# A change to a kernel

A Trainium2 kernel in raw Bass. Each change is traced through the code before it is run; then its result is given, and at the end why.

## The inputs

From the reference program:

~~~python
kernel_name = 'mk_decoder_postln_d2_seqx_r8_d26d7b'
~~~

The reference program's inputs, by name, type and shape:

~~~text
x: float32 [8, 256, 256]
ctx_2048: float32 [8, 64, 256]
L0_attn_in_proj_w: float32 [10272, 256]
L0_attn_conv_w: float32 [6144, 1, 4]
L0_attn_conv_b: float32 [6144]
L0_attn_dt_bias: float32 [32]
L0_attn_A_log: float32 [32]
L0_attn_D: float32 [32]
L0_attn_norm_w: float32 [4096]
L0_attn_out_proj_w: float32 [256, 4096]
L0_xattn_Wq: float32 [256, 256]
L0_xattn_bq: float32 [256]
L0_xattn_Wkv: float32 [256, 512]
L0_xattn_bkv: float32 [512]
L0_xattn_Wp: float32 [256, 256]
L0_xattn_bp: float32 [256]
L0_ffn_gate_w: float32 [704, 256]
L0_ffn_up_w: float32 [704, 256]
L0_ffn_down_w: float32 [256, 704]
L0_ffn_gate_s: float32 [704]
L0_ffn_up_s: float32 [704]
L0_ffn_down_s: float32 [256]
L1_attn_w_norm: float32 [256]
L1_attn_w_qkv: float32 [384, 256]
L1_attn_w_out: float32 [256, 256]
L1_xattn_Wq: float32 [256, 256]
L1_xattn_Wk: float32 [256, 256]
L1_xattn_Wv: float32 [256, 256]
L1_ffn_gate_w: float32 [64, 256]
L1_ffn_w_gate_up: float32 [64, 352, 256]
L1_ffn_w_down: float32 [64, 256, 176]
L1_ffn_ws_gate_up: float32 [704, 256]
L1_ffn_ws_down: float32 [256, 352]
~~~

## The kernel

This version passes the check below. Parts that the changes do not touch are left out, as marked.

~~~python
from contextlib import ExitStack
import numpy as np
import concourse.bass as bass
import concourse.mybir as mybir
F32 = mybir.dt.float32
BF16 = mybir.dt.bfloat16
ALU = mybir.AluOpType
ACT = mybir.ActivationFunctionType
AX = mybir.AxisListType
P = 128
E = 256
KE = E // P
B, S = 8, 256
T = B * S
NT = T // P
# ... lines 16 to 18 left out
I = H * HP
# ... lines 20 to 24 left out
class Resident:
    def __init__(self, nc, ctx):
        def sb(name, shape, dt):
            return ctx.enter_context(nc.sbuf_tensor(name, shape, dt))
        self.x = sb("x_rows", [P, NT, E], F32)
        self.xT = sb("x_cols", [P, KE, T], F32)
        self.ident = sb("ident", [P, P], F32)
        self.identb = sb("identb", [P, P], BF16)
        self.ones = sb("ones", [P, P], F32)
        self.norm_sems = [ctx.enter_context(nc.semaphore(f"norm_{name}"))
# ... lines 35 to 38 left out
        loaded = ctx.enter_context(nc.semaphore("setup_loaded"))
        filled = ctx.enter_context(nc.semaphore("setup_filled"))
        block = ctx.enter_context(nc.Block())
        @block.sync
        def _(sp):
            sp.dma_start(r.xT[:], a["xT"].rearrange("(k p) t -> p k t", p=P)).then_inc(loaded, 16)
            sp.dma_start(r.x[:], a["x"].rearrange("(n p) e -> p n e", p=P)).then_inc(loaded, 16)
            sp.wait_ge(loaded, 32)
        @block.gpsimd
        def _(pool):
            pool.memset(r.ident[:], 0.0)
            pool.memset(r.ones[:], 1.0)
            pool.memset(r.mhalf[:], -0.5).then_inc(filled, 1)
            pool.wait_ge(filled, 1)
            pool.affine_select(out=r.ident[:], in_=r.ident[:], compare_op=ALU.not_equal, fill=1.0,
                               base=0, pattern=[[-1, P]], channel_multiplier=1).then_inc(filled, 1)
        @block.vector
        def _(dve):
            dve.wait_ge(filled, 2)
            dve.tensor_copy(r.identb[:], r.ident[:])
def mamba_stage(nc, a, r):
    with ExitStack() as ctx:
        def sb(name, shape, dt=F32):
            return ctx.enter_context(nc.sbuf_tensor(name, shape, dt))
        def sem(name):
            return ctx.enter_context(nc.semaphore(name))
# ... lines 65 to 70 left out
def mamba_dt(nc, a, r, cum_rows, dtc):
    with ExitStack() as ctx:
        def sb(name, shape, dt=F32):
            return ctx.enter_context(nc.sbuf_tensor(name, shape, dt))
        def sem(name):
            return ctx.enter_context(nc.semaphore(name))
# ... lines 77 to 82 left out
        ones = sb("dt_ones", [H, S])
        ps = [ctx.enter_context(nc.psum_tensor(f"ps_dt{i}", [P, 512], F32)) for i in range(4)]
        pt = [ctx.enter_context(nc.psum_tensor(f"ps_dtt{i}", [P, 8, 2 * H], F32)) for i in range(2)]
        loaded = sem("dt_loaded")
# ... lines 87 to 91 left out
        summed = sem("dt_summed")
        turned = sem("dt_turned")
        stored = sem("dt_stored")
        block = ctx.enter_context(nc.Block())
        @block.sync
        def _(sp):
            sp.dma_start(wdt[:], a["w_dt"].rearrange("(k p) h -> p k h", p=P)).then_inc(loaded, 16)
            sp.dma_start(hpar[:], a["dt_par"]).then_inc(loaded, 16)
            sp.wait_ge(summed, 1)
            sp.dma_start(cum_rows, both[H:2 * H, :]).then_inc(stored, 16)
            sp.wait_ge(stored, 16)
# ... lines 103 to 116 left out
        def _(act):
            act.wait_ge(loaded, 32)
            act.activation(aneg[:], hpar[:, 1:2], ACT.Exp).then_inc(acted, 1)
            act.wait_ge(biased, 1)
            act.activation(mag[:], mag[:], ACT.Exp, scale=-1.0)
            act.drain()
            act.activation(mag[:], mag[:], ACT.Ln, bias=1.0).then_inc(softp, 1)
# ... lines 124 to 147 left out
    for back in range(1, CK):
        if back > 1:
            dve.drain()
        ins = dve.scalar_tensor_tensor(out=out[:, :, back:S], in0=src[:, :, 0:S - back],
                                       scalar=par[:, at + CK - 1 - back:at + CK - back],
                                       in1=out[:, :, back:S], op0=ALU.mult, op1=ALU.add)
    return ins
def mamba_bc(nc, a, r, cb):
    with ExitStack() as ctx:
        def sb(name, shape, dt=F32):
            return ctx.enter_context(nc.sbuf_tensor(name, shape, dt))
        def sem(name):
            return ctx.enter_context(nc.semaphore(name))
        BC = 2
        w = [sb(f"bc_w{i}", [P, KE, BC, N]) for i in range(2)]
        par = [sb(f"bc_par{i}", [P, BC, NPAR]) for i in range(2)]
# ... lines 164 to 168 left out
        loaded = [sem(f"bc_loaded{i}") for i in range(2)]
# ... lines 170 to 173 left out
        silued = sem("bc_silued")
        crossed = sem("bc_crossed")
        kept = sem("bc_kept")
        block = ctx.enter_context(nc.Block())
# ... lines 178 to 189 left out
        def _(pool):
            pool.memset(mask[:], 1.0).then_inc(masked, 1)
            pool.wait_ge(masked, 1)
            for n, at in enumerate((0, S)):
                pool.affine_select(out=mask[:, at:at + P], in_=mask[:, at:at + P], compare_op=ALU.is_ge,
                                   fill=0.0, base=0, pattern=[[1, P]], channel_multiplier=-1).then_inc(masked, 1)
# ... lines 196 to 255 left out
        def sb(name, shape, dt=F32):
            return ctx.enter_context(nc.sbuf_tensor(name, shape, dt))
        def psum(name, shape):
            return ctx.enter_context(nc.psum_tensor(name, shape, F32))
        def sem(name):
            return ctx.enter_context(nc.semaphore(name))
# ... lines 262 to 264 left out
        par = [sb(f"h_par{i}", [P, HG, NPAR]) for i in range(2)]
# ... lines 266 to 281 left out
        py = [psum(f"ps_y{i}", [P, 512]) for i in range(2)]
        po = psum("ps_o", [P, TPB, E])
        pss = psum("ps_ss", [P, 512])
        loaded = [sem(f"h_loaded{i}") for i in range(2)]
# ... lines 286 to 291 left out
        gated = sem("h_gated")
        convolved = sem("h_convolved")
        silued = sem("h_silued")
        turned = sem("h_turned")
        weighed = sem("h_weighed")
        scanned = sem("h_scanned")
        finished = sem("h_finished")
        squared = sem("h_squared")
        outed = sem("h_outed")
        vared = sem("h_vared")
        rooted = sem("h_rooted")
        added = sem("h_added")
        block = ctx.enter_context(nc.Block())
        def loops(eng, body, group=None):
# ... lines 306 to 319 left out
            def body(g, g2, pg, b):
                sp.wait_ge(selected, g * B + b)
                sp.dma_start(cumb[:], cum_rows[bass.ds(g * HG, HG), bass.ds(b * S, S)].partition_broadcast(P)).then_inc(cums, 16)
# ... lines 323 to 474 left out
def norm_stage(nc, a, r, index, out=None):
    tag = f"norm{index}"
    U = 4
    with ExitStack() as ctx:
        def sb(name, shape, dt=F32):
            return ctx.enter_context(nc.sbuf_tensor(f"{tag}_{name}", shape, dt))
# ... lines 481 to 484 left out
        pt = [ctx.enter_context(nc.psum_tensor(f"{tag}_pt{k}", [P, U * P], F32)) for k in range(KE)]
        varied, rooted, normed, turned, kept, stored = r.norm_sems
        block = ctx.enter_context(nc.Block())
# ... lines 488 to 506 left out
        def _(pool):
            with pool.Fori(0, TURNS) as i:
                pool.wait_ge(varied, at + i + 1)
                pool.tensor_tensor(rstd[:], mv[:, :, 1], r.mhalf[:, 0:U], ALU.pow).then_inc(rooted, 1)
# ... lines 511 to 538 left out
XH, XD = 16, E // 16
M = B * 64
KM = M // P
QS = 64
ROUND = 1.5 * 2.0 ** 23
# ... lines 544 to 554 left out
        def sb(name, shape, dt=F32):
            return ctx.enter_context(nc.sbuf_tensor(name, shape, dt))
# ... lines 557 to 566 left out
        def sb(name, shape, dt=F32):
            return ctx.enter_context(nc.sbuf_tensor("xc_" + name, shape, dt))
        def psum(name, shape, dt=F32):
            return ctx.enter_context(nc.psum_tensor("xc_" + name, shape, dt))
        def sem(name):
            return ctx.enter_context(nc.semaphore("xc_" + name))
# ... lines 573 to 588 left out
        loaded = sem("loaded")
        multiplied = sem("multiplied")
        split = sem("split")
        turned = sem("turned")
        freed = sem("freed")
        block = ctx.enter_context(nc.Block())
# ... lines 595 to 673 left out
def xattn0_queries(nc, a, r, keysT, vals, wq, wp, bq, bp):
    with ExitStack() as ctx:
        def sb(name, shape, dt=F32):
            return ctx.enter_context(nc.sbuf_tensor("xq_" + name, shape, dt))
        def psum(name, shape, dt=F32):
            return ctx.enter_context(nc.psum_tensor("xq_" + name, shape, dt))
        def sem(name):
            return ctx.enter_context(nc.semaphore("xq_" + name))
# ... lines 682 to 692 left out
        ex = [sb(f"ex{i}", [P, M]) for i in range(2)]
        pr = [sb(f"pr{i}", [P, M], BF16) for i in range(2)]
# ... lines 695 to 701 left out
        po = [psum(f"po{u}", [P, 512]) for u in range(TPB)]
        cleared = sem("cleared")
        fetched = sem("fetched")
# ... lines 705 to 718 left out
        outed = sem("outed")
        added = sem("added")
        block = ctx.enter_context(nc.Block())
        @block.gpsimd
        def _(pool):
            pool.memset(qparts[:], 0.0).then_inc(cleared, 1)
# ... lines 725 to 752 left out
                def turn(m):
                    pe.wait_ge(rounded, TH * b + m + 1)
                    pe.wait_ge(pkept, TH * b + m - 1 if m >= 2 else TH * b)
                    for c in range(KM):
                        mm = pe.transpose(pa[m % 2][:, c * P:(c + 1) * P], pr[m % 2][:, c * P:(c + 1) * P], r.identb[:])
                    mm.then_inc(pturned, 1)
# ... lines 759 to 812 left out
        def _(dve):
            dve.wait_ge(cleared, 1)
            with dve.Fori(0, B) as b:
# ... lines 816 to 856 left out
                for u in range(TPB):
                    row = r.x[:, bass.ds(b * TPB + u, 1), :].rearrange("p a e -> p (a e)")
                    dve.tensor_tensor(row, row, bp[:], ALU.add)
FI = 704
FT = -(-FI // P)
def ffn0_stage(nc, a, r):
    C = 512
    with ExitStack() as ctx:
        def sb(name, shape, dt=F32):
            return ctx.enter_context(nc.sbuf_tensor("fa_" + name, shape, dt))
        def psum(name, shape, dt=F32):
            return ctx.enter_context(nc.psum_tensor("f0_" + name, shape, dt))
        def sem(name):
            return ctx.enter_context(nc.semaphore("f0_" + name))
        wg = sb("wg", [P, KE, FT * P])
        wu = sb("wu", [P, KE, FT * P])
        wd = sb("wd", [P, FT, E])
        scl = sb("scl", [P, 2, FT])
        dscl = sb("dscl", [P, E])
        sg = [sb(f"sg{i}", [P, C]) for i in range(2)]
        hid = sb("hid", [P, FT, C])
        pg = [psum(f"pg{i}", [P, C]) for i in range(2)]
        pu = [psum(f"pu{i}", [P, C]) for i in range(2)]
        po = [psum(f"po{i}", [P, 512]) for i in range(2)]
        loaded = sem("loaded")
        scaled = sem("scaled")
        gated = sem("gated")
        silued = sem("silued")
        hidden = sem("hidden")
        outed = sem("outed")
        added = sem("added")
        block = ctx.enter_context(nc.Block())
        @block.sync
        def _(sp):
            sp.dma_start(wg[:], a["f0_wg"].rearrange("(k p) f -> p k f", p=P)).then_inc(loaded, 16)
            sp.dma_start(wu[:], a["f0_wu"].rearrange("(k p) f -> p k f", p=P)).then_inc(loaded, 16)
            sp.dma_start(wd[:], a["f0_wd"].rearrange("(f p) e -> p f e", p=P)).then_inc(loaded, 16)
            sp.dma_start(scl[:], a["f0_scl"]).then_inc(loaded, 16)
            sp.dma_start(dscl[:], a["f0_sd"].partition_broadcast(P)).then_inc(loaded, 16)
# ... lines 896 to 923 left out
        def _(dve):
            dve.wait_ge(loaded, 80)
            dve.tensor_tensor(wd[:], wd[:], dscl[:, None, :].to_broadcast([P, FT, E]), ALU.mult).then_inc(scaled, 1)
            with dve.Fori(0, T // C) as c:
# ... lines 928 to 932 left out
                for t in range(C // P):
                    dve.wait_ge(outed, (C // P) * c + t + 1)
                    row = r.x[:, bass.ds(c * (C // P) + t, 1), :].rearrange("p a e -> p (a e)")
# ... lines 936 to 945 left out
        def sb(name, shape, dt=F32):
            return ctx.enter_context(nc.sbuf_tensor("a1_" + name, shape, dt))
# ... lines 948 to 952 left out
def attn1_weights(nc, a, r, wqkv, wout, wscale):
    with ExitStack() as ctx:
        def sb(name, shape, dt=F32):
            return ctx.enter_context(nc.sbuf_tensor("aw_" + name, shape, dt))
        def sem(name):
            return ctx.enter_context(nc.semaphore("aw_" + name))
# ... lines 959 to 962 left out
        loaded = sem("loaded")
        summed = sem("summed")
        spread = sem("spread")
        block = ctx.enter_context(nc.Block())
        @block.sync
        def _(sp):
            for dst, name in zip(raw, ("a1_wqkv", "a1_wout")):
                sp.dma_start(dst[:], a[name].rearrange("(k p) f -> p k f", p=P)).then_inc(loaded, 16)
        @block.tensor
        def _(pe):
            pe.wait_ge(summed, 1)
            pe.matmul(ps[:, 0:2], r.ones[:], sums[:], start=True, stop=True).then_inc(spread, 1)
        @block.vector
        def _(dve):
            dve.wait_ge(loaded, 32)
            for n, w in enumerate(raw):
                ins = dve.tensor_reduce(sums[:, n:n + 1], w[:], AX.XY, ALU.add, apply_absolute_value=True)
# ... lines 980 to 1007 left out
def attn1_tokens(nc, a, r, wqkv, wout, wscale):
    with ExitStack() as ctx:
        def sb(name, shape, dt=F32):
            return ctx.enter_context(nc.sbuf_tensor("at_" + name, shape, dt))
        def psum(name, shape, dt=F32):
            return ctx.enter_context(nc.psum_tensor("at_" + name, shape, dt))
        def sem(name):
            return ctx.enter_context(nc.semaphore("at_" + name))
# ... lines 1016 to 1038 left out
        sc = [sb(f"sc{i}", [P, 512]) for i in range(2)]
        ex = [sb(f"ex{i}", [P, 512]) for i in range(2)]
# ... lines 1041 to 1046 left out
        po = [psum(f"po{u}", [P, 512]) for u in range(TPB)]
        loaded = sem("loaded")
# ... lines 1049 to 1056 left out
        split = sem("split")
# ... lines 1058 to 1065 left out
        outed = sem("outed")
        added = sem("added")
        block = ctx.enter_context(nc.Block())
# ... lines 1069 to 1071 left out
        BANKS = [("k", u, 0) for u in range(TPB)] + [("q", u, n) for u in range(TPB) for n in range(2)]
        NB = len(BANKS)
        @block.sync
        def _(sp):
            sp.dma_start(wnorm[:], a["a1_norm"].partition_broadcast(P)).then_inc(loaded, 16)
            sp.dma_start(cos[:], a["a1_cos"]).then_inc(loaded, 16)
            sp.dma_start(sin[:], a["a1_sin"]).then_inc(loaded, 16)
        @block.gpsimd
        def _(pool):
# ... lines 1081 to 1085 left out
            pool.affine_select(out=causal[:], in_=causal[:], compare_op=ALU.is_ge, fill=NEG, base=0,
                               pattern=[[-1, P]], channel_multiplier=1).then_inc(cleared, 1)
# ... lines 1088 to 1091 left out
        def _(pe):
            pe.wait_ge(cleared, 2)
            with pe.Fori(0, B) as b:
# ... lines 1095 to 1133 left out
                def turn(m):
                    pe.wait_ge(expd, NI * b + m + 1)
                    pe.wait_ge(ekept, NI * b + m - 1 if m >= 2 else NI * b)
                    for i in range(4):
                        mm = pe.transpose(pt[m % 2][:, i * P:(i + 1) * P], ex[m % 2][:, i * P:(i + 1) * P], r.ident[:])
                    mm.then_inc(eturned, 1)
# ... lines 1140 to 1164 left out
        def _(act):
            with act.Fori(0, B) as b:
# ... lines 1167 to 1171 left out
                for u in range(TPB):
                    ins = act.activation(sqs[:, u, :], r.x[:, bass.ds(b * TPB + u, 1), :].rearrange("p a e -> p (a e)"),
# ... lines 1174 to 1192 left out
        def _(dve):
            dve.wait_ge(loaded, 48)
            dve.wait_ge(cleared, 2)
            with dve.Fori(0, B) as b:
# ... lines 1197 to 1265 left out
                for u in range(TPB):
                    row = r.x[:, bass.ds(b * TPB + u, 1), :].rearrange("p a e -> p (a e)")
                    ins = dve.scalar_tensor_tensor(out=row, in0=pab[1][:, u * E:(u + 1) * E], scalar=amax[:, u:u + 1], in1=row,
# ... lines 1269 to 1271 left out
BM = 64
# ... lines 1273 to 1277 left out
        def sb(name, shape, dt=F32):
            return ctx.enter_context(nc.sbuf_tensor("xs_" + name, shape, dt))
# ... lines 1280 to 1284 left out
def xattn1_context(nc, a, r, keysT, vals, wq):
    with ExitStack() as ctx:
        def sb(name, shape, dt=F32):
            return ctx.enter_context(nc.sbuf_tensor("xe_" + name, shape, dt))
        def sem(name):
            return ctx.enter_context(nc.semaphore("xe_" + name))
        ctx2 = sb("ctx2", [P, KE, B, 2, BM])
# ... lines 1292 to 1298 left out
        pk = [ctx.enter_context(nc.psum_tensor(f"xe_pk{b}", [P, 2, E], F32)) for b in range(4)]
        pt = [ctx.enter_context(nc.psum_tensor(f"xe_pt{i}", [P, PACKS, BM], F32)) for i in range(2)]
        loaded = sem("loaded")
# ... lines 1302 to 1309 left out
        block = ctx.enter_context(nc.Block())
        @block.sync
        def _(sp):
            ctxT = a["ctxT"].rearrange("(k p) (b m) -> p k b m", p=P, m=BM)
            for k in range(KE):
                for i in range(2):
                    sp.dma_start(ctx2[:, k, :, i, :], ctxT[:, k]).then_inc(loaded, 16)
# ... lines 1317 to 1319 left out
        def _(pool):
            pool.memset(kpad[:], 0.0)
            pool.memset(half[:], -0.5)
            pool.memset(vals[:], 1.0).then_inc(cleared, 1)
            pool.wait_ge(squared, 1)
            pool.tensor_tensor(rs[:], ss[:], half[:], ALU.pow).then_inc(rooted, 1)
# ... lines 1326 to 1345 left out
        def _(act):
            for b in range(B):
                act.wait_ge(turned, b + 1)
                act.activation(keysT[:, b, :, :], pt[b % 2][:], ACT.Copy).then_inc(kept, 1)
        @block.vector
        def _(dve):
            dve.wait_ge(cleared, 1)
            dve.wait_ge(projected, 1)
            for c in range(4):
                ins = dve.tensor_copy(kk[:, 2 * c:2 * c + 2].rearrange("p b h d -> p b (h d)"), pk[c][:])
            ins.then_inc(emptied, 1)
# ... lines 1357 to 1361 left out
            dve.tensor_scalar(ss[:], ss[:], 1.0 / BD, RMS_EPS, ALU.mult, ALU.add).then_inc(squared, 1)
# ... lines 1363 to 1372 left out
def xattn1_queries(nc, a, r, keysT, vals, wq):
    with ExitStack() as ctx:
        def sb(name, shape, dt=F32):
            return ctx.enter_context(nc.sbuf_tensor("xr_" + name, shape, dt))
        def psum(name, shape, dt=F32):
            return ctx.enter_context(nc.psum_tensor("xr_" + name, shape, dt))
        def sem(name):
            return ctx.enter_context(nc.semaphore("xr_" + name))
# ... lines 1381 to 1391 left out
        ex = [sb(f"ex{i}", [P, 2 * S]) for i in range(2)]
# ... lines 1393 to 1397 left out
        po = [[psum(f"po{u}{i}", [P, 512]) for i in range(2)] for u in range(TPB)]
        cleared = sem("cleared")
        fetched = sem("fetched")
# ... lines 1401 to 1409 left out
        added = sem("added")
        block = ctx.enter_context(nc.Block())
# ... lines 1412 to 1415 left out
        def _(pool):
            pool.memset(qpad[:], 0.0).then_inc(cleared, 1)
            with pool.Fori(0, B) as b:
                pool.wait_ge(squared, b + 1)
                pool.tensor_tensor(rs[:], ss[:], r.mhalf[:, 0:TH], ALU.pow).then_inc(rooted, 1)
        @block.tensor
        def _(pe):
            with pe.Fori(0, B) as b:
                pe.wait_ge(fetched, b + 1)
                pe.wait_ge(added, b)
# ... lines 1426 to 1467 left out
        def _(act):
            with act.Fori(0, B) as b:
# ... lines 1470 to 1472 left out
                act.activation(va[:], vals[:, bass.ds(b, 1)].rearrange("p a h d -> p (a h) d"), ACT.Copy).then_inc(fetched, 1)
                for n in range(NQ):
                    act.wait_ge(qturned, NQ * b + n + 1)
                    act.activation(qT[:, 2 * n:2 * n + 2, :], pt[:], ACT.Copy).then_inc(qkept, 1)
                for m in range(NI):
                    act.wait_ge(scored, NI * b + m + 1)
                    act.wait_ge(mixed, NI * b + m - 1 if m >= 2 else NI * b)
                    act.activation(ex[m % 2][:], ps[m % 2][:], ACT.Exp, scale=float(BD) ** -0.5).then_inc(expd, 1)
        @block.vector
        def _(dve):
            dve.wait_ge(cleared, 1)
            with dve.Fori(0, B) as b:
# ... lines 1485 to 1491 left out
                dve.tensor_scalar(ss[:], ss[:], 1.0 / BD, RMS_EPS, ALU.mult, ALU.add).then_inc(squared, 1)
                dve.wait_ge(rooted, b + 1)
                dve.tensor_tensor(qpad[:, :, :, 0:BD].rearrange("p u h d -> p (u h) d"), q[:].rearrange("p u (h d) -> p (u h) d", d=BD),
                                  rs[:, :, None].to_broadcast([P, TH, BD]), ALU.mult).then_inc(normed, 1)
                dve.wait_ge(mixed, NI * b + NI)
                for u in range(TPB):
                    for hf in range(2):
                        pv = po[u][hf][:, 0:BH * VW].rearrange("p (n w) -> p n w", w=2 * 4 * VW)[:, :, hf * 4 * VW:(hf + 1) * 4 * VW]
                        pv = pv.rearrange("p n (h d) -> p n h d", d=VW)
                        dn = den[:, u, :].rearrange("p (n h) -> p n h", h=8)[:, :, 4 * hf:4 * hf + 4]
                        dve.reciprocal(dn, pv[:, :, :, BD])
                        dve.drain()
                        ov = o[:, u].rearrange("p (n h) d -> p n h d", h=8)[:, :, 4 * hf:4 * hf + 4, :]
                        dve.tensor_tensor(ov, pv[:, :, :, 0:BD], dn[:, :, :, None].to_broadcast([P, BH // 8, 4, BD]), ALU.mult)
                dve.drain()
                rows = r.x[:, bass.ds(b * TPB, TPB), :]
                dve.tensor_tensor(rows, rows, o[:].rearrange("p u h d -> p u (h d)"), ALU.add).then_inc(added, 1)
FE = 176
NE, TOPK = 64, 6
# ... lines 1511 to 1517 stand in the diff
        def sb(name, shape, dt=F32):
            return ctx.enter_context(nc.sbuf_tensor("ro_" + name, shape, dt))
        def sem(name):
            return ctx.enter_context(nc.semaphore("ro_" + name))
        PADC = 2
        wg = sb("wg", [P, KE, NE])
        lg = sb("lg", [P, C])
        top = sb("top", [P, U])
        sc = sb("sc", [P, U, NE + PADC])
        ex = sb("ex", [P, U, NE])
# ... lines 1528 to 1533 stand in the diff
        cleared = sem("cleared")
        multiplied = sem("multiplied")
        kept = sem("kept")
        turned = sem("turned")
        shifted = sem("shifted")
        expd = sem("expd")
        block = ctx.enter_context(nc.Block())
        @block.sync
        def _(sp):
            sp.dma_start(wg[:], a["moe_gate"].rearrange("(k p) f -> p k f", p=P)).then_inc(loaded, 16)
        @block.tensor
        def _(pe):
            pe.wait_ge(loaded, 16)
            with pe.Fori(0, T // C) as i:
                for k in range(KE):
                    mm = pe.matmul(pl[0:NE, :], wg[:, k, :], r.xT[:, k, bass.ds(i * C, C)], start=(k == 0), stop=(k == KE - 1))
# ... lines 1550 to 1556 left out
        def _(act):
            act.wait_ge(cleared, 1)
            with act.Fori(0, T // C) as i:
                act.wait_ge(multiplied, i + 1)
                act.activation(lg[0:NE, :], pl[0:NE, :], ACT.Copy).then_inc(kept, 1)
                act.wait_ge(shifted, i + 1)
                act.activation(ex[:], ex[:], ACT.Exp).then_inc(expd, 1)
        @block.vector
        def _(dve):
            dve.memset(sc[:, :, NE:NE + 1], -1.0)
            dve.memset(sc[:, :, NE + 1:NE + 2], -2.0)
            dve.memset(lg[:], 0.0).then_inc(cleared, 1)
            with dve.Fori(0, T // C) as i:
                dve.wait_ge(turned, i + 1)
                dve.tensor_reduce(top[:], pt[:, :, 0:NE], AX.X, ALU.max)
                dve.drain()
                dve.tensor_tensor(ex[:], pt[:, :, 0:NE], top[:, :, None].to_broadcast([P, U, NE]), ALU.subtract).then_inc(shifted, 1)
                dve.wait_ge(expd, i + 1)
                dve.tensor_reduce(tot[:], ex[:], AX.X, ALU.add)
                dve.drain()
                dve.reciprocal(tot[:], tot[:])
                dve.drain()
                dve.tensor_tensor(sc[:, :, 0:NE], ex[:], tot[:, :, None].to_broadcast([P, U, NE]), ALU.mult)
                dve.drain()
                for u in range(U):
                    dve.max(best[:, u, :], sc[:, u, :])
                dve.drain()
                dve.memset(best[:, :, TOPK:TOPK + 1], -1.0)
# ... lines 1585 to 1609 stand in the diff
        def psum(name, shape, dt=F32):
# ... lines 1611 to 1694 stand in the diff
        setup_stage(nc, a, r)
        for n, stage in enumerate((mamba_stage, xattn0_stage, ffn0_stage, attn1_stage, xattn1_stage, moe_stage)):
            stage(nc, a, r)
            norm_stage(nc, a, r, n, out if n == 5 else None)
def padded(w, shape):
    z = np.zeros(shape, w.dtype)
    z[tuple(slice(0, n) for n in w.shape)] = w
    return z
def layouts(i):
    o = {}
    x = i["x"].reshape(T, E)
    o["x"], o["xT"] = x, x.T
    w = i["L0_attn_in_proj_w"]
    gate, wx, wb, wc, wdt = np.split(w, [I, 2 * I, 2 * I + G * N, 2 * I + 2 * G * N])
    o["w_dt"] = wdt.T
# ... lines 1710 to 1756 left out
~~~

## The check

Each version is built for the chip and then run in the instruction-level simulator with its race detector on. The run must end, and the outputs must be finite and agree with the reference within bounds. A version can fail by a data race, a semaphore race, a deadlock, NaN or inf, wrong values, a read of memory that it has not written, or a refusal by the build. The simulator fills memory that was never written with NaN and refuses most reads of bytes that still belong to an earlier tile.

## Change 1, to the kernel above

~~~diff
--- before.py
+++ after.py
@@ -1511,7 +1511,9 @@
 FR = FE - P
 FSH = 2 * FE
 SLOT_EPS = 1e-20
-def router_stage(nc, a, r, comb):
+GONE = -5.0
+SLOTS = 2 * P
+def router_stage(nc, a, r, comb, chosen):
     C = 512
     U = C // P
     with ExitStack() as ctx:
@@ -1528,6 +1530,7 @@
         tot = sb("tot", [P, U])
         best = sb("best", [P, U, 8])
         rest = sb("rest", [P, U, NE + PADC])
+        pick = sb("pick", [P, U, NE])
         pl = ctx.enter_context(nc.psum_tensor("ro_pl", [P, C], F32))
         pt = ctx.enter_context(nc.psum_tensor("ro_pt", [P, U, P], F32))
         loaded = sem("loaded")
@@ -1585,25 +1588,133 @@
                 dve.memset(best[:, :, TOPK + 1:TOPK + 2], -2.0)
                 dve.drain()
                 for u in range(U):
-                    dve.match_replace(rest[:, u, :], best[:, u, :], sc[:, u, :], 0.0)
+                    dve.match_replace(rest[:, u, :], best[:, u, :], sc[:, u, :], GONE)
                 dve.tensor_reduce(top[:], best[:, :, 0:TOPK], AX.X, ALU.add)
                 dve.drain()
                 dve.tensor_scalar(top[:], top[:], SLOT_EPS, None, ALU.add)
-                dve.tensor_tensor(ex[:], sc[:, :, 0:NE], rest[:, :, 0:NE], ALU.subtract)
-                dve.drain()
+                dve.tensor_scalar(pick[:], rest[:, :, 0:NE], GONE, None, ALU.is_equal)
+                dve.drain()
+                dve.tensor_copy(chosen[:, bass.ds(i * U, U), :], pick[:])
+                dve.tensor_tensor(ex[:], sc[:, :, 0:NE], pick[:], ALU.mult)
                 dve.reciprocal(top[:], top[:])
                 dve.drain()
                 dve.tensor_tensor(comb[:, bass.ds(i * U, U), :], ex[:], top[:, :, None].to_broadcast([P, U, NE]), ALU.mult)
                 dve.drain()
 def moe_stage(nc, a, r):
     with ExitStack() as ctx:
-        comb = ctx.enter_context(nc.sbuf_tensor("comb", [P, NT, NE + 2], F32))
-        router_stage(nc, a, r, comb[:, :, 0:NE])
-        experts_stage(nc, a, r, comb)
-def experts_stage(nc, a, r, comb):
+        def sb(name, shape, dt=F32):
+            return ctx.enter_context(nc.sbuf_tensor("moe_" + name, shape, dt))
+        listed = nc.dram_tensor("moe_list", (P * 2 * P, 2), F32, kind="Internal").ap()
+        rows_in = nc.dram_tensor("moe_rows_in", (T + SLOTS, E), F32, kind="Internal").ap()
+        rows_out = nc.dram_tensor("moe_rows_out", (T + SLOTS, E), F32, kind="Internal").ap()
+        slots = sb("slots", [P, NT, TOPK], mybir.dt.uint32)
+        record = sb("record", [P, NT, TOPK, 2])
+        table = sb("table", [1, NE + 1], mybir.dt.int32)
+        with ExitStack() as ctx2:
+            comb = ctx2.enter_context(nc.sbuf_tensor("moe_comb", [P, NT, NE], F32))
+            chosen = ctx2.enter_context(nc.sbuf_tensor("moe_chosen", [P, NT, NE], BF16))
+            router_stage(nc, a, r, comb, chosen)
+            plan_stage(nc, a, r, comb, chosen, slots, record, table, listed, rows_in, rows_out)
+        experts_stage(nc, a, r, slots, record, table, listed, rows_in, rows_out)
+def plan_stage(nc, a, r, comb, chosen, slots, record, table, listed, rows_in, rows_out):
+    with ExitStack() as ctx:
+        def sb(name, shape, dt=F32):
+            return ctx.enter_context(nc.sbuf_tensor("pl_" + name, shape, dt))
+        def sem(name):
+            return ctx.enter_context(nc.semaphore("pl_" + name))
+        HT = NT // 2
+        onesb = sb("onesb", [P, P], BF16)
+        before = sb("before", [P, P], BF16)
+        count = sb("count", [P, NT + 1, NE])
+        tiles = sb("tiles", [P, NE])
+        upto = sb("upto", [P, NE])
+        first = sb("first", [P, NE])
+        ones = sb("ones", [P, NE])
+        place = sb("place", [P, NT, NE])
+        best = sb("best", [P, NT, 8])
+        scrap = sb("scrap", [P, TOPK, NE])
+        empty = sb("empty", [P, 2 * P, 2])
+        zero = sb("zero", [P, E])
+        pr = [ctx.enter_context(nc.psum_tensor(f"pl_pr{i}", [P, HT, NE], F32)) for i in range(2)]
+        pc = [ctx.enter_context(nc.psum_tensor(f"pl_pc{i}", [P, HT, NE], F32)) for i in range(2)]
+        filled = sem("filled")
+        ranked = sem("ranked")
+        stored = sem("stored")
+        block = ctx.enter_context(nc.Block())
+        @block.gpsimd
+        def _(pool):
+            pool.memset(onesb[:], 1.0)
+            pool.memset(before[:], 1.0)
+            pool.memset(zero[:], 0.0)
+            pool.memset(empty[:], 0.0)
+            pool.iota(record[:, :, :, 0], pattern=[[P, NT], [0, TOPK]], base=0, channel_multiplier=1,
+                      allow_small_or_imprecise_dtypes=True).then_inc(filled, 1)
+            pool.wait_ge(filled, 1)
+            pool.affine_select(out=before[:], in_=before[:], compare_op=ALU.is_gt, fill=0.0, base=0,
+                               pattern=[[1, P]], channel_multiplier=-1)
+            pool.iota(empty[:, :, 0], pattern=[[1, 2 * P]], base=T, channel_multiplier=0,
+                      allow_small_or_imprecise_dtypes=True).then_inc(filled, 1)
+        @block.sync
+        def _(sp):
+            sp.wait_ge(filled, 2)
+            sp.dma_start(listed.rearrange("(p c) two -> p c two", p=P), empty[:]).then_inc(stored, 16)
+            sp.dma_start(rows_in[0:T, :].rearrange("(n p) e -> p n e", p=P), r.x[:]).then_inc(stored, 16)
+            for n in range(T // P, (T + SLOTS) // P):
+                sp.dma_start(rows_in[n * P:(n + 1) * P, :], zero[:]).then_inc(stored, 16)
+            for n in range((T + SLOTS) // P):
+                sp.dma_start(rows_out[n * P:(n + 1) * P, :], zero[:]).then_inc(stored, 16)
+            sp.wait_ge(stored, (2 + SLOTS // P + (T + SLOTS) // P) * 16)
+        @block.tensor
+        def _(pe):
+            pe.wait_ge(filled, 2)
+            for w, out in ((before, pr), (onesb, pc)):
+                for i in range(2):
+                    mm = pe.matmul(out[i][:].rearrange("p n e -> p (n e)"), w[:],
+                                   chosen[:, i * HT:(i + 1) * HT, :].rearrange("p n e -> p (n e)"), start=True, stop=True)
+            mm.then_inc(ranked, 1)
+        @block.vector
+        def _(dve):
+            dve.memset(count[:, 0, :], 0.0)
+            dve.memset(ones[:], 1.0)
+            dve.wait_ge(ranked, 1)
+            dve.drain()
+            for n in range(NT):
+                dve.tensor_tensor(count[:, n + 1, :], count[:, n, :], pc[n // HT][:, n % HT, :], ALU.add)
+                dve.drain()
+            dve.tensor_scalar(tiles[:], count[:, NT, :], 1.0 / SLOTS, 0.5 - 0.5 / SLOTS, ALU.mult, ALU.add)
+            for i in range(2):
+                dve.tensor_tensor(place[:, i * HT:(i + 1) * HT, :], pr[i][:], count[:, i * HT:(i + 1) * HT, :], ALU.add)
+            dve.drain()
+            dve.tensor_scalar(tiles[:], tiles[:], ROUND, ROUND, ALU.add, ALU.subtract)
+            dve.drain()
+            dve.tensor_scalar(tiles[:], tiles[:], 1.0, None, ALU.max)
+            dve.drain()
+            dve.tensor_tensor_scan(upto[:], ones[:], tiles[:], 0.0, ALU.mult, ALU.add)
+            dve.drain()
+            dve.tensor_tensor(first[:], upto[:], tiles[:], ALU.subtract)
+            dve.memset(table[:, 0:1], 0)
+            dve.tensor_copy(table[:, 1:NE + 1], upto[0:1, :])
+            dve.drain()
+            dve.tensor_scalar(first[:], first[:], float(SLOTS), 1.0, ALU.mult, ALU.add)
+            dve.drain()
+            dve.tensor_tensor(place[:], place[:], first[:, None, :].to_broadcast([P, NT, NE]), ALU.add)
+            dve.drain()
+            dve.tensor_tensor(place[:], place[:], chosen[:], ALU.mult)
+            dve.drain()
+            for n in range(NT):
+                dve.max(best[:, n, :], place[:, n, :])
+            dve.drain()
+            dve.tensor_scalar(slots[:], best[:, :, 0:TOPK], 1.0, None, ALU.subtract)
+            for n in range(NT):
+                for k in range(TOPK):
+                    dve.scalar_tensor_tensor(out=scrap[:, k, :], in0=place[:, n, :], scalar=best[:, n, k:k + 1], in1=comb[:, n, :],
+                                             op0=ALU.is_equal, op1=ALU.mult, accum_out=record[:, n, k, 1:2])
+                dve.drain()
+def experts_stage(nc, a, r, slots, record, table, listed, rows_in, rows_out):
     C = 512
     U = C // P
-    NX = NE + 2
+    NB = 3
+    HS = SLOTS // P
     with ExitStack() as ctx:
         def sb(name, shape, dt=F32):
             return ctx.enter_context(nc.sbuf_tensor("ex_" + name, shape, dt))
@@ -1611,84 +1722,228 @@
             return ctx.enter_context(nc.psum_tensor("ex_" + name, shape, dt))
         def sem(name):
             return ctx.enter_context(nc.semaphore("ex_" + name))
-        NB = 3
         w = [sb(f"w{i}", [P, KE, NB, P]) for i in range(2)]
         wd = [sb(f"wd{i}", [P, 2, E]) for i in range(2)]
+        ws = [sb(f"ws{i}", [P, KE, NB, P]) for i in range(2)]
+        wsd = [sb(f"wsd{i}", [P, 2, E]) for i in range(2)]
         sg = [sb(f"sg{i}", [P, 2, C]) for i in range(2)]
         hid = [sb(f"hid{i}", [P, 2, C]) for i in range(2)]
-        tmp = sb("tmp", [P, 2, E])
+        rsg = sb("rsg", [P, 2, SLOTS])
+        rhid = sb("rhid", [P, 2, SLOTS])
+        lists = sb("lists", [P, 2, P, 2])
+        flat = sb("flat", [P, 2, 2, P])
+        token = sb("token", [P, 2 * P], mybir.dt.uint32)
+        weight = sb("weight", [P, 2 * P])
+        gidx = [sb(f"gidx{u}", [P, 1], mybir.dt.uint32) for u in range(HS)]
+        sidx = [sb(f"sidx{u}", [P, 1], mybir.dt.uint32) for u in range(HS)]
+        wt = sb("wt", [P, HS])
+        xg = [sb(f"xg{u}", [P, E]) for u in range(HS)]
+        xT = sb("xT", [P, KE, SLOTS])
+        y = [sb(f"y{u}", [P, E]) for u in range(HS)]
+        back = sb("back", [P, NT, E])
+        tick = sb("tick", [1, 8])
         pg = [psum(f"pg{i}", [P, C]) for i in range(NB)]
         ph = [psum(f"ph{i}", [P, C]) for i in range(NB)]
         po = [psum(f"po{i}", [P, 512]) for i in range(2)]
+        banks = [pg, ph]
+        sloaded = sem("sloaded")
+        sgated = sem("sgated")
+        ssilued = sem("ssilued")
+        shidden = sem("shidden")
+        souted = sem("souted")
+        sadded = sem("sadded")
+        scattered = sem("scattered")
+        fetched = sem("fetched")
+        split = sem("split")
+        lturned = sem("lturned")
+        lkept = sem("lkept")
         loaded = [sem(f"loaded{i}") for i in range(2)]
+        indexed = sem("indexed")
+        gathered = sem("gathered")
+        xturned = sem("xturned")
+        xkept = sem("xkept")
         gated = sem("gated")
         silued = sem("silued")
         hidden = sem("hidden")
         outed = sem("outed")
-        added = sem("added")
+        weighed = sem("weighed")
+        sindexed = sem("sindexed")
+        summed = sem("summed")
+        finished = sem("finished")
         block = ctx.enter_context(nc.Block())
         NC = T // C
-        banks = [pg, ph]
+        TILES = T * TOPK // SLOTS + NE
+        def tiles(eng, body):
+            with eng.Fori(0, NE // 2) as e2:
+                for par in range(2):
+                    start = eng.value_load(table[0:1, bass.ds(e2 * 2 + par, 1)], min_val=0, max_val=TILES - 1)
+                    end = eng.value_load(table[0:1, bass.ds(e2 * 2 + par + 1, 1)], min_val=1, max_val=TILES)
+                    with eng.Fori(start, end) as j:
+                        body(j, par, e2)
         @block.sync
         def _(sp):
-            with sp.Fori(0, NX // 2) as e2:
-                for pe_ in range(2):
-                    e = e2 * 2 + pe_
-                    sp.wait_ge(outed, e2 * (2 * NC * U))
-                    sp.dma_start(w[pe_][:], a["moe_w"][e]).then_inc(loaded[pe_], 16)
-                    sp.dma_start(wd[pe_][:], a["moe_wd"][e]).then_inc(loaded[pe_], 16)
+            for e in range(2):
+                sp.dma_start(ws[e][:], a["moe_w"][NE + e]).then_inc(sloaded, 16)
+                sp.dma_start(wsd[e][:], a["moe_wd"][NE + e]).then_inc(sloaded, 16)
+            with sp.Fori(0, NE // 2) as e2:
+                for par in range(2):
+                    start = sp.value_load(table[0:1, bass.ds(e2 * 2 + par - (1 if par else 0), 1)], min_val=0, max_val=TILES - 1)
+                    if par:
+                        sp.wait_ge(outed, start)
+                    else:
+                        sp.wait_ge(outed, start)
+                    sp.dma_start(w[par][:], a["moe_w"][bass.ds(e2 * 2 + par, 1)].rearrange("a p k c m -> (a p) k c m")).then_inc(loaded[par], 16)
+                    sp.dma_start(wd[par][:], a["moe_wd"][bass.ds(e2 * 2 + par, 1)].rearrange("a p k e -> (a p) k e")).then_inc(loaded[par], 16)
+            total = sp.value_load(table[0:1, NE:NE + 1], min_val=NE, max_val=TILES)
+            sp.wait_ge(summed, total * (16 * HS))
+            sp.dma_start(back[:], rows_out[0:T, :].rearrange("(n p) e -> p n e", p=P)).then_inc(finished, 16)
+        @block.gpsimd
+        def _(pool):
+            for n in range(NT):
+                for k in range(TOPK):
+                    pool.indirect_dma_start(out=listed[:, :], out_offset=bass.IndirectOffsetOnAxis(ap=slots[:, n, k:k + 1], axis=0),
+                                            in_=record[:, n, k, :], in_offset=None).then_inc(scattered, 16)
+            pool.wait_ge(scattered, NT * TOPK * 16)
+            pool.dma_start(lists[:], listed.rearrange("(i p s) two -> p i s two", i=2, p=P)).then_inc(fetched, 16)
+            pool.memset(tick[:], 0.0)
+            pool.drain()
+            def gather(n):
+                pool.wait_ge(indexed, n + 1)
+                pool.wait_ge(xturned, n)
+                pool.tensor_tensor(tick[:], tick[:], tick[:], ALU.mult)
+                for u in range(HS):
+                    pool.indirect_dma_start(out=xg[u][:], out_offset=None, in_=rows_in[:, :],
+                                            in_offset=bass.IndirectOffsetOnAxis(ap=gidx[u][:, 0:1], axis=0)).then_inc(gathered, 16)
+            def body(j, par, e2):
+                gather(j + 1)
+                pool.wait_ge(sindexed, j + 1)
+                pool.wait_ge(weighed, j + 1)
+                pool.wait_ge(summed, j * (16 * HS))
+                pool.tensor_tensor(tick[:], tick[:], tick[:], ALU.mult)
+                for u in range(HS):
+                    pool.indirect_dma_start(out=rows_out[:, :], out_offset=bass.IndirectOffsetOnAxis(ap=sidx[u][:, 0:1], axis=0),
+                                            in_=y[u][:], in_offset=None, compute_op=ALU.add).then_inc(summed, 16)
+            gather(0)
+            tiles(pool, body)
         @block.tensor
         def _(pe):
-            with pe.Fori(0, NX // 2) as e2:
-                for par in range(2):
-                    with pe.Fori(0, NC // 2) as i:
-                        n = (e2 * 2 + par) * NC + i * 2
-                        pe.wait_ge(loaded[par], (e2 + 1) * 32)
-                        for v in range(2):
-                            pe.wait_ge(hidden, n)
-                            for c in range(NB):
-                                for k in range(KE):
-                                    mm = pe.matmul(banks[v][c][:], w[par][:, k, c, :], r.xT[:, k, bass.ds(i * (2 * C) + v * C, C)],
-                                                   start=(k == 0), stop=(k == KE - 1))
-                            mm.then_inc(gated, 1)
-                        for v in range(2):
-                            pe.wait_ge(hidden, n + v + 1)
-                            for t in range(U):
-                                pe.wait_ge(added, (n + v) * U + t - 1 if (t >= 2 or v) else n * U)
-                                pe.matmul(po[t % 2][:, 0:E], hid[v][:, 0, t * P:(t + 1) * P], wd[par][:, 0, :], start=True, stop=False)
-                                pe.matmul(po[t % 2][:, 0:E], hid[v][0:FR, 1, t * P:(t + 1) * P], wd[par][0:FR, 1, :],
-                                          start=False, stop=True).then_inc(outed, 1)
+            pe.wait_ge(sloaded, 64)
+            for e in range(2):
+                with pe.Fori(0, NC // 2) as i:
+                    n = i * 2 + e * NC
+                    for v in range(2):
+                        pe.wait_ge(shidden, n)
+                        for c in range(NB):
+                            for k in range(KE):
+                                mm = pe.matmul(banks[v][c][:], ws[e][:, k, c, :], r.xT[:, k, bass.ds(i * (2 * C) + v * C, C)],
+                                               start=(k == 0), stop=(k == KE - 1))
+                        mm.then_inc(sgated, 1)
+                    for v in range(2):
+                        pe.wait_ge(shidden, n + v + 1)
+                        for t in range(U):
+                            pe.wait_ge(sadded, (n + v) * U + t - 1 if (t >= 2 or v) else n * U)
+                            pe.matmul(po[t % 2][:, 0:E], hid[v][:, 0, t * P:(t + 1) * P], wsd[e][:, 0, :], start=True, stop=False)
+                            pe.matmul(po[t % 2][:, 0:E], hid[v][0:FR, 1, t * P:(t + 1) * P], wsd[e][0:FR, 1, :],
+                                      start=False, stop=True).then_inc(souted, 1)
+            pe.wait_ge(split, 1)
+            for i in range(2):
+                for c in range(2):
+                    mm = pe.transpose(ph[2][:, (c * 2 + i) * P:(c * 2 + i + 1) * P], flat[:, i, c, :], r.ident[:])
+            mm.then_inc(lturned, 1)
+            pe.wait_ge(sadded, 2 * NC * U)
+            def turn(n):
+                pe.wait_ge(gathered, (n + 1) * (16 * HS))
+                pe.wait_ge(xkept, n)
+                for k in range(KE):
+                    for u in range(HS):
+                        mm = pe.transpose(ph[0][:, (k * HS + u) * P:(k * HS + u + 1) * P], xg[u][:, k * P:(k + 1) * P], r.ident[:])
+                mm.then_inc(xturned, 1)
+            def body(j, par, e2):
+                pe.wait_ge(loaded[par], (e2 + 1) * 32)
+                pe.wait_ge(xkept, j + 1)
+                pe.wait_ge(hidden, j)
+                for c in range(NB):
+                    for k in range(KE):
+                        mm = pe.matmul(pg[c][:, 0:SLOTS], w[par][:, k, c, :], xT[:, k, :], start=(k == 0), stop=(k == KE - 1))
+                mm.then_inc(gated, 1)
+                turn(j + 1)
+                pe.wait_ge(hidden, j + 1)
+                pe.wait_ge(weighed, j)
+                for u in range(HS):
+                    pe.matmul(po[u][:, 0:E], rhid[:, 0, u * P:(u + 1) * P], wd[par][:, 0, :], start=True, stop=False)
+                    mm = pe.matmul(po[u][:, 0:E], rhid[0:FR, 1, u * P:(u + 1) * P], wd[par][0:FR, 1, :], start=False, stop=True)
+                mm.then_inc(outed, 1)
+            turn(0)
+            tiles(pe, body)
         @block.scalar
         def _(act):
-            with act.Fori(0, NX // 2) as e2:
-                for par in range(2):
-                    with act.Fori(0, NC // 2) as i:
-                        n = (e2 * 2 + par) * NC + i * 2
-                        for v in range(2):
-                            act.wait_ge(hidden, n)
-                            act.wait_ge(gated, n + v + 1)
-                            act.activation(sg[v][:, 0, :], banks[v][0][:], ACT.Silu)
-                            act.activation(sg[v][0:FR, 1, :], banks[v][2][0:FR, :], ACT.Silu).then_inc(silued, 1)
+            for e in range(2):
+                with act.Fori(0, NC // 2) as i:
+                    n = i * 2 + e * NC
+                    for v in range(2):
+                        act.wait_ge(shidden, n)
+                        act.wait_ge(sgated, n + v + 1)
+                        act.activation(sg[v][:, 0, :], banks[v][0][:], ACT.Silu)
+                        act.activation(sg[v][0:FR, 1, :], banks[v][2][0:FR, :], ACT.Silu).then_inc(ssilued, 1)
+            def keep(n):
+                act.wait_ge(xturned, n + 1)
+                act.wait_ge(gated, n)
+                act.activation(xT[:], ph[0][:].rearrange("p (k s) -> p k s", k=KE), ACT.Copy).then_inc(xkept, 1)
+            def body(j, par, e2):
+                act.wait_ge(gated, j + 1)
+                act.wait_ge(hidden, j)
+                act.activation(rsg[:, 0, :], pg[0][:, 0:SLOTS], ACT.Silu)
+                act.activation(rsg[0:FR, 1, :], pg[2][0:FR, 0:SLOTS], ACT.Silu).then_inc(silued, 1)
+                keep(j + 1)
+            keep(0)
+            tiles(act, body)
         @block.vector
         def _(dve):
-            dve.memset(comb[:, :, NE:NX], 1.0)
-            with dve.Fori(0, NX // 2) as e2:
-                for par in range(2):
-                    with dve.Fori(0, NC // 2) as i:
-                        n = (e2 * 2 + par) * NC + i * 2
-                        for v in range(2):
-                            dve.wait_ge(silued, n + v + 1)
-                            dve.wait_ge(outed, n * U)
-                            dve.tensor_tensor(hid[v][:, 0, :], banks[v][1][:], sg[v][:, 0, :], ALU.mult)
-                            dve.tensor_tensor(hid[v][0:FR, 1, :], banks[v][2][64:64 + FR, :], sg[v][0:FR, 1, :], ALU.mult).then_inc(hidden, 1)
-                        for v in range(2):
-                            for t in range(U):
-                                dve.wait_ge(outed, (n + v) * U + t + 1)
-                                tile = (i * 2 + v) * U + t
-                                row = r.x[:, bass.ds(tile, 1), :].rearrange("p a e -> p (a e)")
-                                wt = comb[:, bass.ds(tile, 1), bass.ds(e2 * 2 + par, 1)].rearrange("p a e -> p (a e)")
-                                dve.scalar_tensor_tensor(out=row, in0=po[t % 2][:, 0:E], scalar=wt, in1=row,
-                                                         op0=ALU.mult, op1=ALU.add).then_inc(added, 1)
+            for e in range(2):
+                with dve.Fori(0, NC // 2) as i:
+                    n = i * 2 + e * NC
+                    for v in range(2):
+                        dve.wait_ge(ssilued, n + v + 1)
+                        dve.wait_ge(souted, n * U)
+                        dve.tensor_tensor(hid[v][:, 0, :], banks[v][1][:], sg[v][:, 0, :], ALU.mult)
+                        dve.tensor_tensor(hid[v][0:FR, 1, :], banks[v][2][64:64 + FR, :], sg[v][0:FR, 1, :], ALU.mult).then_inc(shidden, 1)
+                    for v in range(2):
+                        for t in range(U):
+                            dve.wait_ge(souted, (n + v) * U + t + 1)
+                            row = r.x[:, bass.ds((i * 2 + v) * U + t, 1), :].rearrange("p a e -> p (a e)")
+                            dve.tensor_tensor(row, po[t % 2][:, 0:E], row, ALU.add).then_inc(sadded, 1)
+            dve.wait_ge(fetched, 16)
+            dve.tensor_copy(flat[:].rearrange("p i c s -> p i s c"), lists[:]).then_inc(split, 1)
+            dve.wait_ge(lturned, 1)
+            dve.tensor_copy(token[:], ph[2][:, 0:2 * P])
+            dve.tensor_copy(weight[:], ph[2][:, 2 * P:4 * P])
+            dve.drain()
+            def index(n):
+                dve.wait_ge(gathered, n * (16 * HS))
+                for u in range(HS):
+                    ins = dve.tensor_copy(gidx[u][:], token[:, bass.ds(n * HS + u, 1)])
+                ins.then_inc(indexed, 1)
+            def body(j, par, e2):
+                index(j + 1)
+                dve.wait_ge(silued, j + 1)
+                dve.wait_ge(outed, j)
+                dve.tensor_tensor(rhid[:, 0, :], pg[1][:, 0:SLOTS], rsg[:, 0, :], ALU.mult)
+                dve.tensor_tensor(rhid[0:FR, 1, :], pg[2][64:64 + FR, 0:SLOTS], rsg[0:FR, 1, :], ALU.mult).then_inc(hidden, 1)
+                dve.wait_ge(summed, j * (16 * HS))
+                for u in range(HS):
+                    ins = dve.tensor_copy(sidx[u][:], token[:, bass.ds(j * HS + u, 1)])
+                ins.then_inc(sindexed, 1)
+                dve.tensor_copy(wt[:], weight[:, bass.ds(j * HS, HS)])
+                dve.drain()
+                dve.wait_ge(outed, j + 1)
+                for u in range(HS):
+                    ins = dve.tensor_scalar(y[u][:], po[u][:, 0:E], wt[:, u:u + 1], None, ALU.mult)
+                ins.then_inc(weighed, 1)
+            index(0)
+            tiles(dve, body)
+            dve.wait_ge(finished, 16)
+            dve.drain()
+            dve.tensor_tensor(r.x[:], r.x[:], back[:], ALU.add)
 def build(nc, a, out):
     with ExitStack() as ctx:
         r = Resident(nc, ctx)
~~~

### Trace

1. Hunks in order.
 - Router signature: `chosen` added, with `GONE = -5.0` and `SLOTS = 256`.
 - Router buffers: `pick` [P,U,64].
 - Router tail: `match_replace` fills with GONE; `pick`, `chosen` and `comb` are written.
 - `moe_stage`: DRAM `listed` (32768x2), `rows_in` and `rows_out` (2304x256); SBUF `slots`, `record`, `table`.
 - `plan_stage`: four one-bank PSUM tensors; semaphores `filled`, `ranked`, `stored`.
 - `experts_stage`: the two shared experts run first, then routed tiles of 256 slots with gather and scatter-add. Eight PSUM banks (pg 3, ph 3, po 2) and many semaphores.

2. Router. `rest` and `top` are written, then `drain`. `top` gets its epsilon and `pick` is computed from `rest`; another drain; then `chosen` and `ex` read `pick`, and `reciprocal` reads `top`. Does the value -5.0 collide with live data? `sc` holds probabilities, with pads -1 and -2. `best` slots 6 and 7 are set to -1 and -2, so they match only the pads. Exactly six picks per row; every dependent read stands behind a drain.

3. Plan constants. NT=16, HT=8, so `pr[i]` is 8*64=512 fp32, one bank; four banks in total. `before[p,i]` is 1 where i-p>0, a strict rank. `tiles = count/256 + 0.5 - 0.5/256`, rounded: count 0 gives 0 (then max 1), 256 gives 1.498→1, 257 gives 1.502→2. This is a ceiling. The total is at most 48+64=112=`TILES`. Slot numbers stay below 28672, inside 32768. `place` is one-based, so unchosen zeros lose in `max`. `slots` subtracts 1.

4. Plan ordering. Pool memsets precede the first `iota(...).then_inc(filled, 1)`; Pool waits 1 before `affine_select`. The Trainium skill's GPSIMD page warns that instructions reading another core's partitions need a wait; here each core reads its own partitions and a wait exists besides. `filled` 2 gates SP and PE. `stored`: 1+1+2+18=22 DMAs, 352; the wait is (2+2+18)*16=352. DVE waits `ranked`, which follows `filled` 2, before writing `record[...,1]`; the iota wrote only component 0. The running `count` has a drain per trip, and so does each chain to `first`, `place` and `best`. `table` gets element 0 by memset and 1..64 by copy; the stage's block ends before it is loaded.

5. Record and operands. `accum_out=record[:, n, k, 1:2]` should hold the sum over 64 of one matching weight. The builder's accumulation rule for this op is not printed; addition makes the value right. `scrap` rows differ by k and a drain separates n. BF16 `before`, `onesb` and `chosen` hold only 0 and 1, and PSUM sums to at most 128 in fp32, exact. Each DVE op has one PSUM tensor at most.

6. Table to lists. `empty` row p*256+c holds token 2048+c, weight 0. `lists[p,i,s]` is slot i*16384+p*128+s. The transpose of `flat[:, i, c, :]` goes to `ph[2]` columns (c*2+i)*128, so `token[s, q]` is slot q*128+s. Tile j uses columns 2j, 2j+1, that is slots 256j..256j+255. Largest n is 112 in `index(j+1)`, column 225 < 256. Padding tokens go to 2047 < row < 2304, zeroed in `rows_in`. Duplicates in one scatter-add would lose sums, as the DMA page warns; an expert lists each token once and padding tokens in one aligned tile are distinct, also between u=0 and u=1. Successive tiles may share tokens, and `pool.wait_ge(summed, j * (16 * HS))` separates them.

7. Scatter of `record`: 96 indirect DMAs in flight write `listed`, at unique rows. `scattered` is awaited at 96*16=1536 before the fetch. Is that a race? The rows are disjoint; a checker that took the whole tensor as written would object, but that is not shown by any printed line.

8. Shared experts. NC=4, U=4. e=0: n=0,2; e=1: n=4,6. `sadded` ends at 32=`2 * NC * U`. The structure matches the old loop, with weights in their own buffers. PE then waits `split`, raised after the DVE's last read of `ph[2]`; ACT's reads of `ph[2]` precede `ssilued`, which precedes that. `turn(0)` reuses `ph[0]` only after `sadded` 32.

9. Routed trip j=0. DVE `index(0)` → `indexed` 1; Pool `gather(0)`; PE `turn(0)` waits `gathered` 32; ACT `keep(0)` → `xkept` 1; PE waits `loaded`, `xkept` 1, then `gated` 1. DVE `index(1)` waits `gathered` 32 → `indexed` 2; Pool `gather(1)` waits `xturned` 1; PE `turn(1)` waits `gathered` 64 and `xkept` 1. ACT silu → `silued` 1, DVE `hidden` 1, PE down product, `outed` 1, DVE `weighed` 1, Pool scatter. ACT `keep(1)` waits `xturned` 2 and `gated` 1, so `xT` is free. No cycle.

10. Middle trip j=50. PE rewrites `pg` after `hidden` 50, covering DVE, and through `silued` ACT. `rhid` is overwritten after `outed` 50. `po` is overwritten after `weighed` 50. `y` and `sidx` are overwritten after `summed` 1600, when scatter 49 has landed. `gidx` for 51 waits `gathered` 1632. `xg` is refilled after `xturned` 51. `wt` is read behind a drain. Each DMA wait asks the full multiple, and no later DMA on that semaphore can be issued before it is met, so partial counts cannot satisfy it.

11. Weights. `sp` loads `table[2*e2]` for both parities. For par=0 the previous user of `w[0]` ended at table[2*e2-1], so the wait is stronger than needed; for par=1 the previous user of `w[1]` ended at table[2*e2], exact. `outed` reaches that without the new weights. Last tile: total T0, PE's `turn(T0)` consumes `gather(T0)` and ACT's `keep(T0)` follows. SP waits `summed` T0*32, loads `back`; DVE waits 16 and adds after a drain.

12. `tick`. Pool squares `tick` in place, after `pool.drain()` for its memset only. Is one tick ordered with the next? From gather(j+1) to the scatter tick, the wait on `weighed` j+1 goes through `turn(j+1)` and the gather. From scatter tick j to the tick of gather(j+2), the waits `indexed` and `xturned` do not descend from the scatter. Both touch partition 0, core 0, which the GPSIMD page describes as starting the next instruction when it finishes its share of the last; the page's hazard is a different core. Ordered on that statement, though a stricter detector would complain here.

13. SBUF growth is about 60 KiB per partition in the expert stage (back 16 KiB, shared weights 10 KiB, others small) beside 32 KiB of `r.x` and `r.xT`; well under 208 KiB.

14. Weighing. No certain fault was met. The open risks are the `tick` chain, the concurrent scatters and the accumulator form. The riskiest new access is the scatter-add into `rows_out`, closed by `pool.wait_ge(summed, j * (16 * HS))` and unique rows per tile. The forecast is a pass.

Verdict before the run: it passes the check (chance of passing: 66 in 100).

### Result

The version failed with a data race.

~~~text
RaceCondition: Single-core race (core 0)
READ(ex_tick) without proper synchronization with prior op WRITE(ex_tick) which is Pool instruction #497, but this READ is only synchronized with Pool instructions through #496.
Prior Instruction I-6572 :  PL TensorTensor wait:S[ex_xturned]>=0 out=[dt.float32@ex_tick_set:[[8, 1], [1, 8]]] in=[dt.float32@ex_tick_set:[[8, 1], [1, 8]], dt.float32@ex_tick_set:[[8, 1], [1, 8]]] op=AluOpType.mult 
Current Instruction I-6625 :  PL TensorTensor wait:S[ex_xturned]>=R[Pool_tmp_6622] out=[dt.float32@ex_tick_set:[[8, 1], [1, 8]]] in=[dt.float32@ex_tick_set:[[8, 1], [1, 8]], dt.float32@ex_tick_set:[[8, 1], [1, 8]]] op=AluOpType.mult 
~~~

## Trying a fix

The prior line, I-6572, waits on `ex_xturned` for 0, so it is the tick of `gather(0)`, Pool instruction #497. The current line, I-6625, waits on `ex_xturned` against a register, so it is the tick of `gather(j + 1)` inside `body`. It reads `tick`, which #497 wrote, yet is synchronized only through #496. The added line `pool.tensor_tensor(tick[:], tick[:], tick[:], ALU.mult)` raises no semaphore. `indexed` comes from DVE, and `xturned` follows gather DMAs whose `gathered` increments do not report the tick's completion. The one `pool.drain()` covers the memset only. Step 12 looked at the scatter-to-gather pair and accepted queue order. Each tick needs completion of the one before: a drain at the head of `gather`, and another before the scatter tick, which has the same slip.

~~~diff
--- before.py
+++ after.py
@@ -1807,6 +1807,6 @@
             pool.dma_start(lists[:], listed.rearrange("(i p s) two -> p i s two", i=2, p=P)).then_inc(fetched, 16)
             pool.memset(tick[:], 0.0)
-            pool.drain()
             def gather(n):
+                pool.drain()
                 pool.wait_ge(indexed, n + 1)
                 pool.wait_ge(xturned, n)
@@ -1817,4 +1817,5 @@
             def body(j, par, e2):
                 gather(j + 1)
+                pool.drain()
                 pool.wait_ge(sindexed, j + 1)
                 pool.wait_ge(weighed, j + 1)
~~~

Every tick now follows a Pool drain that comes after the previous access, the same order that let the first tick read the memset without complaint. Both the gather and the scatter form are covered, across loop trips too. The drains add no semaphore count and no space, and the waits keep their order, so no cycle arises. What remains is code the failed run had not reached: chiefly the two scatter-adds in flight on `rows_out`, and the final sum. Chance of passing: 77 in 100.

The patched version passed the check.

The pass confirms that the two drains together satisfy the detector; the patched version was not run on a chip. The patch cures the fault: each tick now starts after the one before has finished, and the change is kept whole. The drain in front of the scatter's tick was never tested alone, so the run does not prove that it was needed.

## Why change 1 failed

The failed run gives the rule of this check: a Pool read needs the completion of an earlier Pool write to the same bytes, and queue order is not enough. The completion semaphore of a DMA that Pool issued after a compute write, with no wait or drain for that write in between, is no substitute. Before the change `experts_stage` had no Pool block and no `tick`.

A chip would not be harmed in its result: `tick` is set to 0.0 ahead of a drain, 0 times 0 stays 0, and no other printed line reads it. Not run.

The trace in hindsight. Step 12 went wrong. It stood at the right place and even said that a stricter detector would complain, yet in the same sentence ruled "Ordered on that statement", taking the start order on one Q7 core for the ordering that the check demands.

It also called the step from the gather's tick to the scatter's tick ordered, because `weighed` goes "through `turn(j+1)` and the gather". That chain proves only that the DMAs landed. From one gather's tick to the next, with no scatter between, as at `gather(0)` and `gather(1)`, the step never looked. The contrast was printed: `plan_stage` has `pool.wait_ge(filled, 1)` between dependent Pool instructions.

Step 13's sum is too high: the new expert buffers come to about 42 KiB per partition, not 60.

To carry over. When a change adds a Pool compute instruction that reads and writes the same scratch on every trip, look for a drain, or a wait that the increment of that instruction or of a later Pool compute instruction leads to, directly or through another engine, before each next one; without one of these, a semaphore raised by a DMA issued after it does not cover it in this check.
